# First trip of the context-projection loops peeled, and the output-path semaphores s_y and s_yd started from an offset

A Trainium2 kernel in raw Bass, reviewed for correctness before it was run.

## The reference

~~~python
import numpy as np
import jax
import jax.numpy as jnp
def _softmax(x, axis=-1):
    return jax.nn.softmax(x, axis=axis)
def _gelu(x):
    return jax.nn.gelu(x, approximate=True)
def _silu(x):
    return jax.nn.silu(x)
def _sigmoid(x):
    return jax.nn.sigmoid(x)
def _layernorm(x, axis=-1, eps=1e-05):
    m = jnp.mean(x, axis=axis, keepdims=True)
    v = jnp.var(x, axis=axis, keepdims=True)
    return (x - m) / jnp.sqrt(v + eps)
def _scatter_add(tgt, idx, src, axis=0):
    return tgt.at[idx].add(src)
def _segment_sum(src, seg, n):
    return jax.ops.segment_sum(src, seg, n)
kernel_name = 'mk_xattn_ffn_d2_seqx_r4_1ad2f1'
def setup_inputs(seed: int=0):
    np.random.seed(seed)
    _w = jnp.asarray
    def _rec_inputs():
        import jax
        import jax.numpy as jnp
        _rk = jax.random.key(seed)
        x = 7.22e-05 + 1 * jax.random.normal(jax.random.fold_in(_rk, 1), (32, 256, 256), jnp.float32)
        _lenS = 256 - jax.random.randint(jax.random.fold_in(_rk, 7), (32,), 0, max(1, 256 // 4) + 1, jnp.int32)
        _lenS2 = 77 - jax.random.randint(jax.random.fold_in(_rk, 8), (32,), 0, max(1, 77 // 4) + 1, jnp.int32)
        _ctx_768P = jax.random.normal(jax.random.fold_in(_rk, 11), (32, 16, 192), jnp.float32)
        _ctx_768c = jax.random.dirichlet(jax.random.fold_in(_rk, 511), 0.3 * jnp.ones((16,), jnp.float32), (32, 77))
        _ctx_768t = jnp.einsum('bsk,bkd->bsd', _ctx_768c, _ctx_768P)
        _ctx_768t = _ctx_768t * jax.lax.rsqrt(jnp.mean(jnp.square(_ctx_768t)) + 1e-12) * 0.953939
        ctx_768 = 2.09791e-05 + 1.00001 * (_ctx_768t + 0.3 * jax.random.normal(jax.random.fold_in(_rk, 611), (32, 77, 192), jnp.float32))
        return (x, ctx_768)
    x, ctx_768 = _rec_inputs()
    def _L0_xattn_setup():
        import jax, jax.numpy as jnp
        import numpy as np
        HEADS = 16
        DIM_HEAD = 64
        key = jax.random.key(seed)
        ks = jax.random.split(key, 7)
        B, Nq, Dq = (4, 512, 256)
        Nk, Dc = (256, 192)
        inner = HEADS * DIM_HEAD
        sq = 1.0 / np.sqrt(Dq)
        sc = 1.0 / np.sqrt(Dc)
        si = 1.0 / np.sqrt(inner)
        return {'x': jax.random.normal(ks[0], (B, Nq, Dq), dtype=jnp.float32), 'context': jax.random.normal(ks[1], (B, Nk, Dc), dtype=jnp.float32), 'Wq': jax.random.normal(ks[2], (Dq, inner), dtype=jnp.float32) * sq, 'Wk': jax.random.normal(ks[3], (Dc, inner), dtype=jnp.float32) * sc, 'Wv': jax.random.normal(ks[4], (Dc, inner), dtype=jnp.float32) * sc, 'Wo': jax.random.normal(ks[5], (inner, Dq), dtype=jnp.float32) * si, 'bo': jax.random.normal(ks[6], (Dq,), dtype=jnp.float32) * 0.01}
    _L0_xattn_all = _L0_xattn_setup()
    _L0_xattn_in = {k: v for k, v in _L0_xattn_all.items() if k in ('Wq', 'Wk', 'Wv', 'Wo', 'bo')}
    del _L0_xattn_all
    def _L0_ffn_setup():
        import jax, jax.numpy as jnp
        import numpy as np
        DIM = 256
        HIDDEN = 768
        SCALE = 1.0 / 127.0
        def _dequant(w_int, dtype):
            return w_int.astype(dtype) * jnp.asarray(SCALE, dtype)
        key = jax.random.key(seed)
        k_x, k_g, k_u, k_d = jax.random.split(key, 4)
        x = jax.random.normal(k_x, (4, 512, DIM), dtype=jnp.float32)
        w_gate = jax.random.randint(k_g, (HIDDEN, DIM), -127, 128, dtype=jnp.int32)
        w_up = jax.random.randint(k_u, (HIDDEN, DIM), -127, 128, dtype=jnp.int32)
        w_down = jax.random.randint(k_d, (DIM, HIDDEN), -127, 128, dtype=jnp.int32)
        return {'x': x, 'w_gate': w_gate, 'w_up': w_up, 'w_down': w_down}
    _L0_ffn_all = _L0_ffn_setup()
    _L0_ffn_in = {k: v for k, v in _L0_ffn_all.items() if k in ('w_gate', 'w_up', 'w_down')}
    del _L0_ffn_all
    def _L1_xattn_setup():
        import jax, jax.numpy as jnp
        import numpy as np
        HEADS = 16
        DIM_HEAD = 64
        key = jax.random.key(seed)
        ks = jax.random.split(key, 7)
        b, n, m = (2, 512, 256)
        query_dim, context_dim = (256, 192)
        inner = HEADS * DIM_HEAD
        s_q = 1.0 / np.sqrt(query_dim)
        s_c = 1.0 / np.sqrt(context_dim)
        s_i = 1.0 / np.sqrt(inner)
        return {'x': jax.random.normal(ks[0], (b, n, query_dim), jnp.float32), 'context': jax.random.normal(ks[1], (b, m, context_dim), jnp.float32), 'Wq': jax.random.normal(ks[2], (query_dim, inner), jnp.float32) * s_q, 'Wk': jax.random.normal(ks[3], (context_dim, inner), jnp.float32) * s_c, 'Wv': jax.random.normal(ks[4], (context_dim, inner), jnp.float32) * s_c, 'Wo': jax.random.normal(ks[5], (inner, query_dim), jnp.float32) * s_i, 'bo': jax.random.normal(ks[6], (query_dim,), jnp.float32) * 0.01}
    _L1_xattn_all = _L1_xattn_setup()
    _L1_xattn_in = {k: v for k, v in _L1_xattn_all.items() if k in ('Wq', 'Wk', 'Wv', 'Wo', 'bo')}
    del _L1_xattn_all
    def _L1_ffn_setup():
        import jax, jax.numpy as jnp
        import numpy as np
        INT8_MAX = 127.0
        def _absmax_scale(x, axes):
            amax = jnp.max(jnp.abs(x), axis=axes, keepdims=True)
            return jnp.maximum(amax, 1e-12) / INT8_MAX
        key = jax.random.key(seed)
        k1, k2 = jax.random.split(key)
        lhs = jax.random.normal(k1, (4, 2048, 256), dtype=jnp.float32)
        rhs = jax.random.normal(k2, (256, 256), dtype=jnp.float32)
        return {'lhs': lhs, 'rhs': rhs}
    _L1_ffn_all = _L1_ffn_setup()
    _L1_ffn_in = {k: v for k, v in _L1_ffn_all.items() if k in ('rhs',)}
    del _L1_ffn_all
    return {'x': x, 'ctx_768': ctx_768, 'L0_xattn_Wq': _L0_xattn_in['Wq'], 'L0_xattn_Wk': _L0_xattn_in['Wk'], 'L0_xattn_Wv': _L0_xattn_in['Wv'], 'L0_xattn_Wo': _L0_xattn_in['Wo'], 'L0_xattn_bo': _L0_xattn_in['bo'], 'L0_ffn_w_gate': _L0_ffn_in['w_gate'], 'L0_ffn_w_up': _L0_ffn_in['w_up'], 'L0_ffn_w_down': _L0_ffn_in['w_down'], 'L1_xattn_Wq': _L1_xattn_in['Wq'], 'L1_xattn_Wk': _L1_xattn_in['Wk'], 'L1_xattn_Wv': _L1_xattn_in['Wv'], 'L1_xattn_Wo': _L1_xattn_in['Wo'], 'L1_xattn_bo': _L1_xattn_in['bo'], 'L1_ffn_rhs': _L1_ffn_in['rhs']}
def reference(x, ctx_768, L0_xattn_Wq, L0_xattn_Wk, L0_xattn_Wv, L0_xattn_Wo, L0_xattn_bo, L0_ffn_w_gate, L0_ffn_w_up, L0_ffn_w_down, L1_xattn_Wq, L1_xattn_Wk, L1_xattn_Wv, L1_xattn_Wo, L1_xattn_bo, L1_ffn_rhs):
    import jax
    import jax.numpy as jnp
    def _L0_xattn_ref(x, context, Wq, Wk, Wv, Wo, bo):
        import jax, jax.numpy as jnp
        import numpy as np
        HEADS = 16
        DIM_HEAD = 64
        B, Nq, _ = x.shape
        Nk = context.shape[1]
        h, dh = (HEADS, DIM_HEAD)
        q = (x @ Wq).reshape(B, Nq, h, dh)
        k = (context @ Wk).reshape(B, Nk, h, dh)
        v = (context @ Wv).reshape(B, Nk, h, dh)
        scale = 1.0 / jnp.sqrt(jnp.asarray(dh, dtype=x.dtype))
        scores = jnp.einsum('bqhd,bkhd->bhqk', q, k) * scale
        attn = jax.nn.softmax(scores, axis=-1)
        out = jnp.einsum('bhqk,bkhd->bqhd', attn, v).reshape(B, Nq, h * dh)
        return out @ Wo + bo
    def _L0_ffn_ref(x, w_gate, w_up, w_down):
        import jax, jax.numpy as jnp
        import numpy as np
        DIM = 256
        HIDDEN = 768
        SCALE = 1.0 / 127.0
        def _dequant(w_int, dtype):
            return w_int.astype(dtype) * jnp.asarray(SCALE, dtype)
        wg = _dequant(w_gate, x.dtype)
        wu = _dequant(w_up, x.dtype)
        wd = _dequant(w_down, x.dtype)
        gate = jnp.einsum('bsd,hd->bsh', x, wg)
        up = jnp.einsum('bsd,hd->bsh', x, wu)
        h = jax.nn.silu(gate) * up
        return jnp.einsum('bsh,dh->bsd', h, wd)
    def _L1_xattn_ref(x, context, Wq, Wk, Wv, Wo, bo):
        import jax, jax.numpy as jnp
        import numpy as np
        HEADS = 16
        DIM_HEAD = 64
        b, n, _ = x.shape
        h, d = (HEADS, DIM_HEAD)
        scale = d ** (-0.5)
        q = (x @ Wq).reshape(b, n, h, d).transpose(0, 2, 1, 3)
        k = (context @ Wk).reshape(b, -1, h, d).transpose(0, 2, 1, 3)
        v = (context @ Wv).reshape(b, -1, h, d).transpose(0, 2, 1, 3)
        sim = jnp.einsum('bhid,bhjd->bhij', q, k) * scale
        attn = jax.nn.softmax(sim, axis=-1)
        out = jnp.einsum('bhij,bhjd->bhid', attn, v)
        out = out.transpose(0, 2, 1, 3).reshape(b, n, h * d)
        return out @ Wo + bo
    def _L1_ffn_ref(lhs, rhs):
        import jax, jax.numpy as jnp
        import numpy as np
        INT8_MAX = 127.0
        def _absmax_scale(x, axes):
            amax = jnp.max(jnp.abs(x), axis=axes, keepdims=True)
            return jnp.maximum(amax, 1e-12) / INT8_MAX
        lhs_scale = _absmax_scale(lhs, (2,))
        rhs_scale = _absmax_scale(rhs, (0,))
        q_lhs = jnp.clip(jnp.round(lhs / lhs_scale), -INT8_MAX, INT8_MAX).astype(jnp.int8)
        q_rhs = jnp.clip(jnp.round(rhs / rhs_scale), -INT8_MAX, INT8_MAX).astype(jnp.int8)
        acc = jax.lax.dot_general(q_lhs, q_rhs, (((2,), (0,)), ((), ())), preferred_element_type=jnp.int32)
        return acc.astype(jnp.float32) * lhs_scale * rhs_scale
    x = x + _L0_xattn_ref(_layernorm(x, axis=-1), ctx_768, L0_xattn_Wq, L0_xattn_Wk, L0_xattn_Wv, L0_xattn_Wo, L0_xattn_bo)
    x = x + _L0_ffn_ref(_layernorm(x, axis=-1), L0_ffn_w_gate, L0_ffn_w_up, L0_ffn_w_down)
    x = x + _L1_xattn_ref(_layernorm(x, axis=-1), ctx_768, L1_xattn_Wq, L1_xattn_Wk, L1_xattn_Wv, L1_xattn_Wo, L1_xattn_bo)
    x = x + _L1_ffn_ref(_layernorm(x, axis=-1), L1_ffn_rhs)
    return x
_drawn_inputs = setup_inputs
def setup_inputs(seed=0):
    import zlib
    import numpy as np
    out = dict(_drawn_inputs(seed))
    spreads = {}
    factors = {'L0_xattn_bo': 4.286,
     'L1_xattn_Wq': 8.0,
     'L1_xattn_Wk': 8.0,
     'L1_xattn_Wv': 8.0,
     'L1_xattn_Wo': 8.0,
     'L1_xattn_bo': 8.0,
     'L1_ffn_rhs': 3.421}
    for name, (base, spread) in spreads.items():
        noise = np.random.default_rng([zlib.crc32(name.encode()), seed]).standard_normal(out[name].shape)
        drawn = base * np.exp(spread * noise) if base else spread * noise
        out[name] = jnp.asarray(drawn.astype(out[name].dtype))
    for name, factor in factors.items():
        out[name] = (out[name] * factor).astype(out[name].dtype)
    return out
~~~

## The kernel before

This version passed the check below.

Parts that the change does not touch are left out, as marked.

~~~python
from contextlib import ExitStack
import numpy as np
import concourse.bass as bass
from concourse import mybir
ALU = mybir.AluOpType
ACT = mybir.ActivationFunctionType
F32 = mybir.dt.float32
F32R = mybir.dt.float32r
F16 = mybir.dt.float16
I32 = mybir.dt.int32
AX_X = mybir.AxisListType.X
P = 128
HEADS, DH = 16, 64
UNITS = 4
HPU = HEADS // UNITS
PPU = HPU // 2
EPS = 1e-5
INT8_MAX = 127.0
MAGIC = 1.5 * 2.0 ** 23
def xattn_ffn_kernel(nc, x, ctx, wq0, wk0, wv0, wo0, bo0, w_gate, w_up, w_down,
                     wq1, wk1, wv1, wo1, bo1, rhs, out):
    B, NQ, D = x.shape
    NK, DC = ctx.shape[1], ctx.shape[2]
    INNER = HEADS * DH
    HID = w_gate.shape[0]
    QT = NQ // P
    KT = D // P
    MT = INNER // P
    HC = HID // P
    DCR = DC - P
    TOK = B * NK
    GRP = 352
    NG = TOK // GRP
    SUB = [(0, P), (P, P), (2 * P, GRP - 2 * P)]
    assert NG * GRP == TOK and DCR == 64 and KT == 2 and QT == 2 and HC == 6
    NB = 2 * B
    G_SCALE = 0.5 / INT8_MAX
    FFN_SCALE = 0.5 / INT8_MAX ** 3
    stack = ExitStack()
    with stack:
        def sb(name, shape, dt, where=stack):
            return where.enter_context(nc.sbuf_tensor(name, shape, dt))
        def sem(name):
            return stack.enter_context(nc.semaphore(name))
        keys_d = [nc.dram_tensor(f"keys_{l}", (2, MT, P, TOK), F16).ap() for l in range(2)]
        vals_d = [nc.dram_tensor(f"vals_{l}", (2, TOK, INNER), F16).ap() for l in range(2)]
        mid_d = nc.dram_tensor("mid_x", (B, NQ, D), F32).ap()
# ... lines 48 to 61 left out
        psum = stack.enter_context(nc.psum_tensor("psum", [P, 8, 512], F32))
# ... lines 63 to 114 left out
        NI, NT = len(items), len(turned)
# ... lines 116 to 120 left out
        RJ = NI + NT
# ... lines 122 to 135 left out
        HALVES = INNER // 512
        KVL = MT + 3 * HALVES
        KVT = 2 * KVL
        RING = 4
# ... lines 140 to 158 left out
        with nc.Block() as block:
            @block.sync
            def _(sp):
# ... lines 162 to 177 left out
                        d = dst[:, 0:KT * D].rearrange("p (t d) -> p t d", d=D)
                        sp.dma_start(d, rhs.rearrange("(t p) d -> p t d", p=P)).then_inc(s_raw[j % 2], 16)
                for l, bo in enumerate((bo0, bo1)):
                    src = bo.rearrange("(o d) -> o d", o=1).to_broadcast([P, D])
                    sp.dma_start(bo_b[l][:, :], src).then_inc(s_bo, 16)
                def load_group(i):
                    for (t0, n), t in zip(SUB, range(3)):
                        rows = ctx_t[bass.ds(i * GRP + t0, n), :]
                        sp.dma_start(cx[0:n, t, 0:DC], rows).then_inc(s_cx, 16)
                        sp.dma_start(cx[0:n, t, DC:2 * P], rows[:, P:DC]).then_inc(s_cx, 16)
                load_group(0)
                def stores(i):
                    for l in range(2):
                        sp.wait_ge(s_kvf, RING + i * KVT + l * KVL + MT)
                        for part in range(2):
                            sp.dma_start(keys_d[l][part].rearrange("m p t -> p m t")[:, :, bass.ds(i * GRP, GRP)],
                                         ks[:, part, :, :]).then_inc(s_sk, 16)
                        sp.wait_ge(s_kvf, RING + i * KVT + (l + 1) * KVL)
                        for (t0, n), t in zip(SUB, range(3)):
                            for part in range(2):
                                sp.dma_start(vals_d[l][part, bass.ds(i * GRP + t0, n), :],
                                             vs[0:n, part, t, :]).then_inc(s_sv, 16)
                with sp.Fori(0, NG - 1) as i:
                    sp.wait_ge(s_ct, 2 * i + 2)
                    load_group(i + 1)
                    stores(i)
                stores(NG - 1)
                sp.wait_ge(s_sk, 16 * 4 * NG)
                sp.wait_ge(s_sv, 16 * 12 * NG)
            @block.gpsimd
            def _(pool):
                pool.memset(ident[:, :], 0.0).then_inc(s_z, 1)
                pool.memset(ident16[:, :], 0.0).then_inc(s_z, 1)
                pool.memset(half_neg[:, :], -0.5).then_inc(s_z, 1)
                pool.memset(eps[:, :], EPS).then_inc(s_z, 1)
                pool.wait_ge(s_z, 4)
                for t in (ident, ident16):
                    pool.affine_select(out=t[:, :], in_=t[:, :], compare_op=ALU.not_equal, fill=1.0, base=0,
                                       pattern=[[-1, P]], channel_multiplier=1).then_inc(s_z, 1)
            @block.scalar
            def _(act):
                for j, (_, hi, lo, scale, rows) in enumerate(items):
                    act.wait_ge(s_raw[j % 2], raw_need[j])
                    act.activation(hi, raw[:, j % 2, :], ACT.Copy, scale=scale).then_inc(s_wh, 1)
                for j, (_, blocks, outs) in enumerate(turned):
                    act.wait_ge(s_wt, j + 1)
                    for k in range(2):
                        o = outs[k]
                        src = psum[:, 2 * (j % 2) + k, 0:3 * P]
                        if len(o.shape) == 3:
                            src = src.rearrange("p (t d) -> p t d", d=P)
                        act.activation(o, src, ACT.Copy).then_inc(s_wte, 1)
                def group(i):
                    act.wait_ge(s_ct, 2 * i + 1)
                    act.wait_ge(s_kv, i * KVT)
                    act.activation(c0h[:, :], psum[:, 0, 0:GRP], ACT.Copy).then_inc(s_ch, 1)
                    act.wait_ge(s_ct, 2 * i + 2)
                    act.activation(c1t[DCR:P, :], psum[DCR:P, 1, 0:GRP], ACT.Copy).then_inc(s_ch, 1)
                    act.activation(c1[0:DCR, :], psum[0:DCR, 1, 0:GRP], ACT.Copy).then_inc(s_ch, 1)
                    for j, (l, kind, a, b) in enumerate(kv_tiles()):
                        rows, cols, place = kv_place(kind, a, b)
                        staging_free(act, i, l, kind, a, b)
                        act.wait_ge(s_kv, i * KVT + j + 1)
                        act.activation(place(0), psum[0:rows, 2 + j % RING, 0:cols], ACT.Copy).then_inc(s_kvh, 1)
                with act.Fori(0, NG) as i:
                    group(i)
            @block.vector
            def _(dve):
                for j, (_, hi, lo, scale, rows) in enumerate(items):
                    dve.wait_ge(s_wh, j + 1)
                    dve.scalar_tensor_tensor(out=lo, in0=raw[0:rows, j % 2, :], scalar=scale,
                                             in1=hi[0:rows, :].bitcast(F32), op0=ALU.mult,
                                             op1=ALU.subtract).then_inc(s_wl, 1)
                for j in range(NT):
                    dve.wait_ge(s_raw[(NI + j) % 2], raw_need[NI + j])
                    if j >= 2:
                        dve.wait_ge(s_wt, j - 1)
                    r = raw_f[j % 2]
                    dve.tensor_copy(r[:, :], raw[:, (NI + j) % 2, 0:HID].bitcast(I32)).then_inc(s_int, 1)
                dve.wait_ge(s_rt, 1)
                rt = psum[:, 4, :].rearrange("p (t d) -> p t d", d=D)
                dve.tensor_reduce(r_amax[:, :], rt, AX_X, ALU.max, apply_absolute_value=True).then_inc(s_rq, 1)
                dve.wait_ge(s_rq, 1)
                dve.tensor_scalar(r_scale[:, :], r_amax[:, :], 1e-12, 1.0 / INT8_MAX, ALU.max, ALU.mult).then_inc(s_rq, 1)
                dve.wait_ge(s_rq, 2)
                dve.reciprocal(r_inv[:, :], r_scale[:, :]).then_inc(s_rq, 1)
                dve.wait_ge(s_rq, 3)
# ... lines 265 to 267 left out
                dve.tensor_scalar(r_q2[:, :, :], r_q[:, :, :], -INT8_MAX, MAGIC, ALU.max, ALU.add).then_inc(s_rq, 1)
                dve.wait_ge(s_rq, 6)
                dve.tensor_scalar(r_q[:, :, :], r_q2[:, :, :], MAGIC, None, ALU.subtract).then_inc(s_rq, 1)
                dve.wait_ge(s_z, 6)
                for t in range(KT):
                    dve.tensor_scalar(r_sp[:, t, :], ident[:, :], 0.0, r_scale[:, t:t + 1], ALU.mult, ALU.add).then_inc(s_rq, 1)
                dve.wait_ge(s_rt, 2)
                dve.tensor_copy(rhs_q[:, :, :], psum[:, 5, :].rearrange("p (t d) -> p t d", d=D)).then_inc(s_rq, 1)
                dve.wait_ge(s_rt, 3)
                dve.tensor_copy(rhs_sb[:, :], psum[:, 6, 0:D]).then_inc(s_rq, 1)
                def group(i):
                    dve.wait_ge(s_ch, 3 * i + 1)
                    dve.tensor_tensor(c0l[:, :], psum[:, 0, 0:GRP], c0h[:, :].bitcast(F32),
                                      ALU.subtract).then_inc(s_cl, 1)
                    dve.wait_ge(s_ch, 3 * i + 3)
                    dve.tensor_tensor(c1[DCR:P, :], psum[DCR:P, 1, 0:GRP], c1t[DCR:P, :].bitcast(F32),
                                      ALU.subtract).then_inc(s_cl, 1)
                    for j, (l, kind, a, b) in enumerate(kv_tiles()):
                        rows, cols, place = kv_place(kind, a, b)
                        dve.wait_ge(s_kvh, i * KVT + j + 1)
                        dve.tensor_tensor(place(1), psum[0:rows, 2 + j % RING, 0:cols], place(0),
                                          ALU.subtract).then_inc(s_kvf, 1)
                with dve.Fori(0, NG) as i:
                    group(i)
            @block.tensor
            def _(pe):
                pe.wait_ge(s_z, 6)
                for j, (_, blocks, outs) in enumerate(turned):
                    pe.wait_ge(s_int, j + 1)
                    if j >= 2:
                        pe.wait_ge(s_wte, 2 * (j - 1))
                    for c0, bank, t in blocks:
                        last = pe.transpose(psum[:, 2 * (j % 2) + bank, t * P:(t + 1) * P],
                                            raw_f[j % 2][:, c0:c0 + P], ident[:, :])
                    last.then_inc(s_wt, 1)
                pe.wait_ge(s_raw[RJ % 2], raw_need[RJ])
                for t in range(KT):
                    for k in range(KT):
                        last = pe.transpose(psum[:, 4, t * D + k * P:t * D + (k + 1) * P],
                                            raw[:, RJ % 2, k * D + t * P:k * D + (t + 1) * P], ident[:, :])
                last.then_inc(s_rt, 1)
                pe.wait_ge(s_rq, 7)
                for k in range(KT):
                    for t in range(KT):
                        last = pe.transpose(psum[:, 5, k * D + t * P:k * D + (t + 1) * P],
# ... lines 313 to 320 left out
                pe.wait_ge(s_wl, NI)
                def group(i):
                    pe.wait_ge(s_cx, 96 * i + 96)
                    pe.wait_ge(s_cl, 2 * i)
# ... lines 325 to 327 left out
                                                ident[0:n, 0:n])
                        last.then_inc(s_ct, 1)
                    pe.wait_ge(s_cl, 2 * i + 2)
                    for j, (l, kind, a, b) in enumerate(kv_tiles()):
                        rows, cols, _ = kv_place(kind, a, b)
                        pe.wait_ge(s_kvf, i * KVT + j + 1)
                        o = psum[0:rows, 2 + j % RING, 0:cols]
                        if kind == "k":
                            w = slice(a * P, (a + 1) * P)
                            terms = [(kf_h[0][l][:, w], c0h[:, :]), (kf_h[0][l][:, w], c0l[:, :]),
                                     (kf_l[0][l][:, w], c0h[:, :]), (kf_h[1][l][:, w], c1[:, :]),
                                     (kf_l[1][l][0:DCR, w], c1[0:DCR, :])]
                        else:
                            w = slice(b * 512, (b + 1) * 512)
                            ts = slice(SUB[a][0], SUB[a][0] + rows)
                            terms = [(c0h[:, ts], kf_h[2][l][:, w]), (c0l[:, ts], kf_h[2][l][:, w]),
                                     (c0h[:, ts], kf_l[2][l][:, w]), (c1[:, ts], kf_h[3][l][:, w]),
                                     (c1[0:DCR, ts], kf_l[3][l][0:DCR, w])]
                        for q, (lhsT, r) in enumerate(terms):
                            last = pe.matmul(o, lhsT, r, start=(q == 0), stop=(q == len(terms) - 1))
                        last.then_inc(s_kv, 1)
                pe.sem_inc(s_kvf, RING)
                with pe.Fori(0, NG) as i:
                    group(i)
        early.close()
        x_in = sb("x_in", [P, QT, D], F32)
        x_res = sb("x_res", [P, QT, D], F32)
        xn = sb("xn", [P, QT, D], F32)
        xT_h = sb("xT_h", [P, KT, NQ], F32R)
        xT_l = sb("xT_l", [P, KT, NQ], F32R)
        st1 = sb("st1", [P, QT, 6], F32)
        mv1 = sb("mv1", [P, QT, 2], F32)
        rs1 = sb("rs1", [P, QT], F32)
        ve1 = sb("ve1", [P, QT], F32)
        kb = [sb(f"kb{u}", [P, 2, PPU, 2 * NK], F16) for u in range(UNITS)]
        vb = [sb(f"vb{u}", [NK, 2, HPU * DH], F16) for u in range(UNITS)]
        qT_h = sb("qT_h", [P, PPU, NQ], F16)
        qT_l = sb("qT_l", [P, PPU, NQ], F16)
        nmax = sb("nmax", [P, QT, HPU], F32)
        ex = sb("ex", [P, QT, HPU, NK], F32)
        den = sb("den", [P, QT, HPU], F32)
        rden = sb("rden", [P, QT, HPU], F32)
        pr = sb("pr", [P, QT, HPU, NK], F32)
        pT_h = sb("pT_h", [NK, HPU, NQ], F16)
        pT_l = sb("pT_l", [NK, HPU, NQ], F16)
# ... lines 373 to 396 left out
        SC = psum[:, 0:2, 0:HPU * NK]
        PT = psum[0:NK, 2:4, :].rearrange("p b (h q) -> p b h q", q=NQ)
        OV = psum[:, 4, :].rearrange("p (a q) -> p a q", q=NQ)
        OA = psum[:, 5, :].rearrange("p (t d) -> p t d", d=D)
        RG = [psum[:, 6 + i, :].rearrange("p (a q) -> p a q", q=NQ) for i in range(2)]
        s_kb = [sem(f"s_kb{u}") for u in range(UNITS)]
        s_vb = [sem(f"s_vb{u}") for u in range(UNITS)]
        s_x, s_xr = sem("s_x"), sem("s_xr")
        s_y = sem("s_y")
        s_st, s_mv, s_ve, s_rs, s_xn = (sem(f"s_{a}") for a in ("st", "mv", "ve", "rs", "xn"))
        s_xt, s_xh, s_xl = sem("s_xt"), sem("s_xh"), sem("s_xl")
# ... lines 408 to 416 left out
        s_g, s_th, s_sg, s_hf, s_hh, s_hl = (sem(f"s_{a}") for a in ("g", "th", "sg", "hf", "hh", "hl"))
        s_d, s_yd = sem("s_d"), sem("s_yd")
        s_am, s_ls, s_li, s_qa, s_qb, s_qi = (sem(f"s_{a}") for a in ("am", "ls", "li", "qa", "qb", "qi"))
        s_qt, s_qe = sem("s_qt"), sem("s_qe")
# ... lines 421 to 423 left out
        y_dst = [mid_d.rearrange("b (t p) d -> b p t d", p=P), out.rearrange("b (t p) d -> b p t d", p=P)]
        def as_f16(bank):
            return bank[:, 0, :].bitcast(F16).rearrange("p (k q) -> p k q", q=NQ)
        def batch_of(ap, b):
            return ap[bass.ds(b, 1)].rearrange("o p t d -> (o p) t d")
        def bodies(eng, body):
            body(0, None, 0, 0)
            with eng.Fori(1, B - 1) as h:
                body(h, 0, 0, 0)
            body(B - 1, 0, 0, 1)
            body(B, 0, 1, 1)
            with eng.Fori(B + 1, NB - 1) as h:
                body(h, 1, 1, 1)
            body(NB - 1, 1, 1, None)
            body(NB, 1, None, None)
        with nc.Block() as block:
            @block.sync
            def _(sp):
                def load_keys(u, at, l):
                    cols = bass.ds(at, NK)
                    for part in range(2):
                        for a in range(2):
                            src = keys_d[l][part, u * PPU:(u + 1) * PPU, a * DH:(a + 1) * DH].rearrange(
                                "m p k -> p m k")[:, :, cols]
                            sp.dma_start(kb[u][a * DH:(a + 1) * DH, part, :, a * NK:(a + 1) * NK],
                                         src).then_inc(s_kb[u], 16)
                def load_values(u, at, l):
                    src = vals_d[l].rearrange("r k c -> k r c")[bass.ds(at, NK), :,
                                                               u * HPU * DH:(u + 1) * HPU * DH]
                    sp.dma_start(vb[u][:, :, :], src).then_inc(s_vb[u], 16)
                def load_x(dst, s, b, l):
                    sp.dma_start(dst, batch_of(x_src[l], b)).then_inc(s, 16)
                def ready(e):
                    return e if isinstance(e, int) else sp.snap(e)
                sp.wait_ge(s_kz, UNITS)
                load_x(x_in[:, :, :], s_x, 0, 0)
                for u in range(UNITS):
                    load_keys(u, 0, 0)
                for u in range(UNITS - 1):
                    load_values(u, 0, 0)
                def body(h, lt, lh, ln):
                    n = UNITS * h
                    if lt is not None:
                        b_tail = ready(h - 1 - lt * B)
                    if lh is not None:
                        b_own = ready(h - lh * B)
                        at_own = ready((h - lh * B) * NK)
                    if ln is not None:
                        b_next = ready(h + 1 - ln * B)
                        at_next = ready((h + 1 - ln * B) * NK)
                    if lh is not None:
                        if lt is not None:
                            sp.wait_ge(s_pv, n)
                        load_values(UNITS - 1, at_own, lh)
                    for u in range(UNITS):
                        if ln is not None:
                            if u == 0:
                                if ln == 1:
                                    sp.wait_ge(s_y, 16 * (h + 2 - B))
                                sp.wait_ge(s_xn, QT * (h + 1))
                                load_x(x_in[:, :, :], s_x, b_next, ln)
                            sp.wait_ge(s_s, n + u + 1)
                            load_keys(u, at_next, ln)
                            if u > 0:
                                sp.wait_ge(s_pv, n + u)
                                load_values(u - 1, at_next, ln)
                        if u == 1 and lh is not None:
                            if lh == 1:
                                sp.wait_ge(s_y, 16 * (h + 1 - B))
                            if lt is not None:
                                sp.wait_ge(s_x1, h)
                            load_x(x_res[:, :, :], s_xr, b_own, lh)
                    if lt is not None:
                        sp.wait_ge(s_yd, QT * h)
                        sp.dma_start(batch_of(y_dst[lt], b_tail), y[:, :, :]).then_inc(s_y, 16)
                bodies(sp, body)
                sp.wait_ge(s_y, 16 * NB)
            @block.tensor
            def _(pe):
                def turn(dst, src):
                    for k in range(KT):
                        for t in range(QT):
                            last = pe.transpose(dst[:, k, t * P:(t + 1) * P], src[:, t, k * P:(k + 1) * P],
                                                (ident if src.dtype == F32 else ident16)[:, :])
                    return last
                def scores(n, u):
                    pe.wait_ge(s_ql, n + 1)
                    pe.wait_ge(s_e, n)
                    for t in range(QT):
                        for a in range(PPU):
                            o = SC[:, t, a * 2 * NK:(a + 1) * 2 * NK]
                            ts = slice(t * P, (t + 1) * P)
                            terms = [(qT_h, 0), (qT_h, 1), (qT_l, 0)]
                            for q, (w, part) in enumerate(terms):
                                last = pe.matmul(o, w[:, a, ts], kb[u][:, part, a, :], start=(q == 0), stop=(q == 2))
                    last.then_inc(s_s, 1)
                def turn_probabilities(n):
                    pe.wait_ge(s_p, n + 1)
                    pe.wait_ge(s_pl, 2 * n)
# ... lines 523 to 556 left out
                                hd = 2 * a + b
                                last = pe.matmul(OV[b * DH:(b + 1) * DH, a, :], vb[u][:, part, hd * DH:(hd + 1) * DH],
                                                 pp[:, hd, :], start=(q == 0), stop=(q == 2))
                    last.then_inc(s_pv, 1)
                def gate_up(p, c, o):
                    for a, w in ((0, wgT), (1, wuT)):
                        terms = [(k, xx) for k in range(KT) for xx in (x2T_h, x2T_l)]
                        for q, (k, xx) in enumerate(terms):
                            last = pe.matmul(o[:, a, :], w[:, k, c * P:(c + 1) * P], xx[:, k, :], start=(q == 0),
                                             stop=(q == len(terms) - 1))
                    last.then_inc(s_g, 1)
                def down(t, o):
                    terms = [(c, hh) for c in range(HC) for hh in (hT_h, hT_l)]
                    for q, (c, hh) in enumerate(terms):
                        last = pe.matmul(o[:, 0, :], hh[:, c, t * P:(t + 1) * P], wdT[:, c, :], start=(q == 0),
                                         stop=(q == len(terms) - 1))
                    last.then_inc(s_d, 1)
                def quantised(t, o):
                    for k in range(KT):
                        last = pe.matmul(o[:, 0, :], qiT[:, k, t * P:(t + 1) * P], rhs_q[:, k, :], start=(k == 0),
                                         stop=(k == KT - 1))
                    last.then_inc(s_a1, 1)
                pe.wait_ge(s_xn, QT)
                turn(RG[0], xn).then_inc(s_xt, 1)
                pe.wait_ge(s_xl, 1)
                queries(0, 0, 0, RG[1])
                def body(h, lt, lh, ln):
                    n = UNITS * h
                    held = []
                    def bank(s, value):
                        if len(held) >= 2:
                            pe.wait_ge(*held[-2])
                        elif lt is not None:
                            pe.wait_ge(s_yd, QT * (h - 1))
                        held.append((s, value))
                        return RG[(len(held) - 1) % 2]
                    def next_queries(u):
                        if lh is not None and (u < UNITS - 1 or ln is not None):
                            if u == UNITS - 1:
                                pe.wait_ge(s_xl, h + 2)
                            queries(n + u + 1, (u + 1) % UNITS, lh if u < UNITS - 1 else ln,
                                    bank(s_ql, n + u + 2))
                    p = h - 1
                    pf = p
                    if lt == 1:
                        pf = p - B
                    for u in range(UNITS):
                        own = lh if u > 0 else lt
                        if lh is not None:
                            pe.wait_ge(s_kb[u], 64 * (h + 1))
                            scores(n + u, u)
                        if own is not None:
                            turn_probabilities(n + u - 1)
                        if u == 2 and lt == 0:
                            pe.wait_ge(s_x2, QT * (p + 1))
                            turn(bank(s_x2l, pf + 1), x2).then_inc(s_xt2, 1)
                        if u == 2 and lt == 1:
                            pe.wait_ge(s_qi, pf + 1)
                            turn(as_f16(bank(s_qe, pf + 1)), q_i).then_inc(s_qt, 1)
                        next_queries(u)
                        two_back = lh if u > 1 else lt
                        if two_back is not None and not (lt is None and u < 2):
                            project(n + u - 2, (u - 2) % UNITS, two_back)
                        if own is not None:
                            weigh_values(n + u - 1, (u - 1) % UNITS, 16 * ((h if u == 0 else h + 1)))
                        if u == 2 and ln is not None and lh is not None:
                            pe.wait_ge(s_xn, QT * (h + 2))
                            turn(bank(s_xl, h + 2), xn).then_inc(s_xt, 1)
                        if lt == 0 and u >= 2:
                            if u == 2:
                                pe.wait_ge(s_x2l, pf + 1)
                            for c in (range(0, 3) if u == 2 else range(3, HC)):
                                gate_up(p, c, bank(s_hf, HC * pf + c + 1))
                            if u == 3:
                                pe.wait_ge(s_hl, HC * (pf + 1))
                                for t in range(QT):
                                    down(t, bank(s_yd, QT * p + t + 1))
                        if lt == 1 and u == 3:
                            pe.wait_ge(s_qe, pf + 1)
                            for t in range(QT):
                                quantised(t, bank(s_ya, QT * pf + t + 1))
                bodies(pe, body)
            @block.scalar
            def _(act):
                def high(dst, src):
                    return act.activation(dst, src, ACT.Copy)
                act.wait_ge(s_xt, 1)
                high(xT_h[:, :, :], RG[0]).then_inc(s_xh, 1)
                act.wait_ge(s_q, 1)
                high(qT_h[:, :, :], RG[1]).then_inc(s_qh, 1)
                def body(h, lt, lh, ln):
                    n, p = UNITS * h, h - 1
                    pf = p - B if lt == 1 else p
                    place = -1
                    def bank():
                        nonlocal place
                        place += 1
                        return RG[place % 2]
                    for u in range(UNITS):
# ... lines 656 to 670 left out
                        if u == 2 and lt == 0:
                            act.wait_ge(s_xt2, pf + 1)
                            high(x2T_h[:, :, :], bank()).then_inc(s_x2h, 1)
                        if u == 2 and lt == 1:
                            bank()
                        if lh is not None and (u < UNITS - 1 or ln is not None):
                            act.wait_ge(s_q, n + u + 2)
                            high(qT_h[:, :, :], bank()).then_inc(s_qh, 1)
                        if own is not None:
                            act.wait_ge(s_pv, m + 1)
                            high(oT_h[:, :, :], OV).then_inc(s_oh, 1)
                        if u == 2 and ln is not None and lh is not None:
                            act.wait_ge(s_xt, h + 2)
                            high(xT_h[:, :, :], bank()).then_inc(s_xh, 1)
                        if lt == 0 and u >= 2:
                            for c in (range(0, 3) if u == 2 else range(3, HC)):
                                k = HC * pf + c
                                act.wait_ge(s_g, k + 1)
                                act.activation(th[:, c % 2, :], bank()[:, 0, :], ACT.Tanh,
                                               scale=G_SCALE).then_inc(s_th, 1)
                                if c > 0:
# ... lines 692 to 698 left out
            def _(dve):
# ... lines 700 to 723 left out
                def body(h, lt, lh, ln):
                    n, p = UNITS * h, h - 1
                    pf = p - B if lt == 1 else p
                    place = -1
                    def bank():
                        nonlocal place
                        place += 1
                        return RG[place % 2]
                    for u in range(UNITS):
# ... lines 733 to 762 left out
                        if u == 2 and lt == 0:
                            dve.wait_ge(s_x2h, pf + 1)
                            low(x2T_l[:, :, :], bank(), x2T_h[:, :, :]).then_inc(s_x2l, 1)
                        if u == 2 and lt == 1:
                            dve.wait_ge(s_qt, pf + 1)
                            dve.tensor_copy(qiT[:, :, :], as_f16(bank())).then_inc(s_qe, 1)
                        if lh is not None and (u < UNITS - 1 or ln is not None):
                            dve.wait_ge(s_qh, n + u + 2)
                            low(qT_l[:, :, :], bank(), qT_h[:, :, :]).then_inc(s_ql, 1)
                        if u == 1 and lh is not None and ln is not None:
                            dve.wait_ge(s_x, 16 * (h + 2))
# ... lines 774 to 797 left out
                                dve.wait_ge(s_qa, QT * (pf + 1))
                                dve.tensor_scalar(q_b[:, :, :], q_a[:, :, :], -INT8_MAX, MAGIC, ALU.max,
                                                  ALU.add).then_inc(s_qb, 1)
                                dve.wait_ge(s_qb, pf + 1)
                                dve.tensor_scalar(q_i[:, :, :], q_b[:, :, :], MAGIC, None,
                                                  ALU.subtract).then_inc(s_qi, 1)
                        if u == 2 and ln is not None and lh is not None:
                            dve.wait_ge(s_xh, h + 2)
                            low(xT_l[:, :, :], bank(), xT_h[:, :, :]).then_inc(s_xl, 1)
                        if lt == 0 and u >= 2:
                            for c in (range(0, 3) if u == 2 else range(3, HC)):
                                k = HC * pf + c
                                o = bank()
                                dve.wait_ge(s_th, k + 1)
                                dve.scalar_tensor_tensor(out=sg[:, c % 2, :], in0=th[:, c % 2, :], scalar=1.0,
                                                         in1=o[:, 0, :], op0=ALU.add, op1=ALU.mult).then_inc(s_sg, 1)
                                dve.wait_ge(s_sg, k + 1)
                                if c >= 2:
                                    dve.wait_ge(s_hl, k - 1)
                                dve.tensor_tensor(hf[:, c % 2, :], o[:, 1, :], sg[:, c % 2, :],
                                                  ALU.mult).then_inc(s_hf, 1)
                            if u == 3:
                                dve.wait_ge(s_y, 16 * p)
                                for t in range(QT):
                                    dve.wait_ge(s_d, QT * pf + t + 1)
                                    dve.scalar_tensor_tensor(out=y[:, t, :], in0=bank()[:, 0, :], scalar=FFN_SCALE,
                                                             in1=x1[:, t, :], op0=ALU.mult,
                                                             op1=ALU.add).then_inc(s_yd, 1)
                        if lt == 1 and u == 3:
                            for t in range(QT):
                                dve.wait_ge(s_a1, QT * pf + t + 1)
                                dve.scalar_tensor_tensor(out=ya[:, t, :], in0=bank()[:, 0, :],
                                                         scalar=lsc[:, t:t + 1], in1=rhs_sb[:, :], op0=ALU.mult,
                                                         op1=ALU.mult).then_inc(s_ya, 1)
                            dve.wait_ge(s_y, 16 * p)
                            for t in range(QT):
                                dve.wait_ge(s_ya, QT * pf + t + 1)
                                dve.tensor_tensor(y[:, t, :], ya[:, t, :], x1[:, t, :], ALU.add).then_inc(s_yd, 1)
                bodies(dve, body)
            @block.gpsimd
            def _(pool):
                for u in range(UNITS):
                    pool.memset(kb[u][:, :, :, :], 0.0).then_inc(s_kz, 1)
                def inverse_deviation(mv, ve, rs, s_mv_, s_ve_, s_rs_, g):
                    pool.wait_ge(s_mv_, QT * (g + 1))
                    pool.tensor_tensor(ve[:, :], mv[:, :, 1], eps[:, :], ALU.add).then_inc(s_ve_, 1)
                    pool.wait_ge(s_ve_, g + 1)
                    pool.tensor_tensor(rs[:, :], ve[:, :], half_neg[:, :], ALU.pow).then_inc(s_rs_, 1)
                inverse_deviation(mv1, ve1, rs1, s_mv, s_ve, s_rs, 0)
                def body(h, lt, lh, ln):
                    n, p = UNITS * h, h - 1
                    pf = p - B if lt == 1 else p
                    for u in range(UNITS):
                        if u == 1 and lt is not None:
                            inverse_deviation(mv2, ve2, rs2, s_mv2, s_ve2, s_rs2, p)
                        if lh is not None:
                            pool.wait_ge(s_r, n + u + 1)
# ... lines 855 to 870 left out
_INS = ['x', 'ctx_768', 'L0_xattn_Wq', 'L0_xattn_Wk', 'L0_xattn_Wv', 'L0_xattn_Wo', 'L0_xattn_bo',
        'L0_ffn_w_gate', 'L0_ffn_w_up', 'L0_ffn_w_down', 'L1_xattn_Wq', 'L1_xattn_Wk', 'L1_xattn_Wv',
        'L1_xattn_Wo', 'L1_xattn_bo', 'L1_ffn_rhs']
_OUTS = [((32, 256, 256), 'float32')]
def kernel(**inputs):
    import numpy as _np
    import concourse.bacc as _bacc
    from concourse import mybir as _mybir
    from concourse.bass_utils import run_bass_kernel_spmd as _run
    nc = _bacc.Bacc("TRN2", target_bir_lowering=False, num_devices=1)
    arrays, args = {}, []
    for name in _INS:
        a = _np.ascontiguousarray(inputs[name])
        arrays[f"in_{name}_dram"] = a
        args.append(nc.dram_tensor(f"in_{name}_dram", a.shape, _mybir.dt.from_np(a.dtype), kind="ExternalInput").ap())
    for i, (shape, dtype) in enumerate(_OUTS):
        dt = _mybir.dt.from_np(_np.dtype(dtype))
        args.append(nc.dram_tensor(f"out_{i}_dram", shape, dt, kind="ExternalOutput").ap())
# ... lines 889 to 892 left out
~~~

## The change

The first group of the key/value projection phase is issued as straight code on each engine that loops over groups, and the hardware loops then start at 1. In the main phase `s_y` starts at 16 and `s_yd` at `QT`, through one `sem_inc` each, and every wait on them moves up by the same amount. No wait inside a runtime loop then has to compare against zero. The work, its order and its buffers stay as they were.

~~~diff
--- before.py
+++ after.py
@@ -196,12 +196,15 @@
                         for (t0, n), t in zip(SUB, range(3)):
                             for part in range(2):
                                 sp.dma_start(vals_d[l][part, bass.ds(i * GRP + t0, n), :],
                                              vs[0:n, part, t, :]).then_inc(s_sv, 16)
-                with sp.Fori(0, NG - 1) as i:
+                def next_group(i):
                     sp.wait_ge(s_ct, 2 * i + 2)
                     load_group(i + 1)
                     stores(i)
+                next_group(0)
+                with sp.Fori(1, NG - 1) as i:
+                    next_group(i)
                 stores(NG - 1)
                 sp.wait_ge(s_sk, 16 * 4 * NG)
                 sp.wait_ge(s_sv, 16 * 12 * NG)
             @block.gpsimd
@@ -238,9 +241,10 @@
                         rows, cols, place = kv_place(kind, a, b)
                         staging_free(act, i, l, kind, a, b)
                         act.wait_ge(s_kv, i * KVT + j + 1)
                         act.activation(place(0), psum[0:rows, 2 + j % RING, 0:cols], ACT.Copy).then_inc(s_kvh, 1)
-                with act.Fori(0, NG) as i:
+                group(0)
+                with act.Fori(1, NG) as i:
                     group(i)
             @block.vector
             def _(dve):
                 for j, (_, hi, lo, scale, rows) in enumerate(items):
@@ -286,9 +290,10 @@
                         rows, cols, place = kv_place(kind, a, b)
                         dve.wait_ge(s_kvh, i * KVT + j + 1)
                         dve.tensor_tensor(place(1), psum[0:rows, 2 + j % RING, 0:cols], place(0),
                                           ALU.subtract).then_inc(s_kvf, 1)
-                with dve.Fori(0, NG) as i:
+                group(0)
+                with dve.Fori(1, NG) as i:
                     group(i)
             @block.tensor
             def _(pe):
                 pe.wait_ge(s_z, 6)
@@ -346,9 +351,10 @@
                         for q, (lhsT, r) in enumerate(terms):
                             last = pe.matmul(o, lhsT, r, start=(q == 0), stop=(q == len(terms) - 1))
                         last.then_inc(s_kv, 1)
                 pe.sem_inc(s_kvf, RING)
-                with pe.Fori(0, NG) as i:
+                group(0)
+                with pe.Fori(1, NG) as i:
                     group(i)
         early.close()
         x_in = sb("x_in", [P, QT, D], F32)
         x_res = sb("x_res", [P, QT, D], F32)
@@ -454,8 +460,9 @@
                 def load_x(dst, s, b, l):
                     sp.dma_start(dst, batch_of(x_src[l], b)).then_inc(s, 16)
                 def ready(e):
                     return e if isinstance(e, int) else sp.snap(e)
+                sp.sem_inc(s_y, 16)
                 sp.wait_ge(s_kz, UNITS)
                 load_x(x_in[:, :, :], s_x, 0, 0)
                 for u in range(UNITS):
                     load_keys(u, 0, 0)
@@ -478,9 +485,9 @@
                     for u in range(UNITS):
                         if ln is not None:
                             if u == 0:
                                 if ln == 1:
-                                    sp.wait_ge(s_y, 16 * (h + 2 - B))
+                                    sp.wait_ge(s_y, 16 * (h + 3 - B))
                                 sp.wait_ge(s_xn, QT * (h + 1))
                                 load_x(x_in[:, :, :], s_x, b_next, ln)
                             sp.wait_ge(s_s, n + u + 1)
                             load_keys(u, at_next, ln)
@@ -488,17 +495,17 @@
                                 sp.wait_ge(s_pv, n + u)
                                 load_values(u - 1, at_next, ln)
                         if u == 1 and lh is not None:
                             if lh == 1:
-                                sp.wait_ge(s_y, 16 * (h + 1 - B))
+                                sp.wait_ge(s_y, 16 * (h + 2 - B))
                             if lt is not None:
                                 sp.wait_ge(s_x1, h)
                             load_x(x_res[:, :, :], s_xr, b_own, lh)
                     if lt is not None:
-                        sp.wait_ge(s_yd, QT * h)
+                        sp.wait_ge(s_yd, QT * (h + 1))
                         sp.dma_start(batch_of(y_dst[lt], b_tail), y[:, :, :]).then_inc(s_y, 16)
                 bodies(sp, body)
-                sp.wait_ge(s_y, 16 * NB)
+                sp.wait_ge(s_y, 16 * (NB + 1))
             @block.tensor
             def _(pe):
                 def turn(dst, src):
                     for k in range(KT):
@@ -575,8 +582,9 @@
                     for k in range(KT):
                         last = pe.matmul(o[:, 0, :], qiT[:, k, t * P:(t + 1) * P], rhs_q[:, k, :], start=(k == 0),
                                          stop=(k == KT - 1))
                     last.then_inc(s_a1, 1)
+                pe.sem_inc(s_yd, QT)
                 pe.wait_ge(s_xn, QT)
                 turn(RG[0], xn).then_inc(s_xt, 1)
                 pe.wait_ge(s_xl, 1)
                 queries(0, 0, 0, RG[1])
@@ -586,9 +594,9 @@
                     def bank(s, value):
                         if len(held) >= 2:
                             pe.wait_ge(*held[-2])
                         elif lt is not None:
-                            pe.wait_ge(s_yd, QT * (h - 1))
+                            pe.wait_ge(s_yd, QT * h)
                         held.append((s, value))
                         return RG[(len(held) - 1) % 2]
                     def next_queries(u):
                         if lh is not None and (u < UNITS - 1 or ln is not None):
@@ -629,9 +637,9 @@
                                 gate_up(p, c, bank(s_hf, HC * pf + c + 1))
                             if u == 3:
                                 pe.wait_ge(s_hl, HC * (pf + 1))
                                 for t in range(QT):
-                                    down(t, bank(s_yd, QT * p + t + 1))
+                                    down(t, bank(s_yd, QT * (p + 1) + t + 1))
                         if lt == 1 and u == 3:
                             pe.wait_ge(s_qe, pf + 1)
                             for t in range(QT):
                                 quantised(t, bank(s_ya, QT * pf + t + 1))
@@ -816,9 +824,9 @@
                                     dve.wait_ge(s_hl, k - 1)
                                 dve.tensor_tensor(hf[:, c % 2, :], o[:, 1, :], sg[:, c % 2, :],
                                                   ALU.mult).then_inc(s_hf, 1)
                             if u == 3:
-                                dve.wait_ge(s_y, 16 * p)
+                                dve.wait_ge(s_y, 16 * (p + 1))
                                 for t in range(QT):
                                     dve.wait_ge(s_d, QT * pf + t + 1)
                                     dve.scalar_tensor_tensor(out=y[:, t, :], in0=bank()[:, 0, :], scalar=FFN_SCALE,
                                                              in1=x1[:, t, :], op0=ALU.mult,
@@ -828,9 +836,9 @@
                                 dve.wait_ge(s_a1, QT * pf + t + 1)
                                 dve.scalar_tensor_tensor(out=ya[:, t, :], in0=bank()[:, 0, :],
                                                          scalar=lsc[:, t:t + 1], in1=rhs_sb[:, :], op0=ALU.mult,
                                                          op1=ALU.mult).then_inc(s_ya, 1)
-                            dve.wait_ge(s_y, 16 * p)
+                            dve.wait_ge(s_y, 16 * (p + 1))
                             for t in range(QT):
                                 dve.wait_ge(s_ya, QT * pf + t + 1)
                                 dve.tensor_tensor(y[:, t, :], ya[:, t, :], x1[:, t, :], ALU.add).then_inc(s_yd, 1)
                 bodies(dve, body)
~~~

## The check

The check is the build for the chip, then a run in the instruction-level simulator with its race detector on. The run must end, and the outputs must be finite and agree with the reference within bounds. The ways it can end:

A. it passes
B. a data race: two accesses to the same memory (SBUF, PSUM or DRAM) that nothing orders, a PSUM bank conflict among them
C. a semaphore race: a wait that different increments can meet, or an increment or clear that is not ordered with a wait and can change what the wait sees
D. deadlock or hang: instructions wait on each other for ever, whether the build finds the cycle, the simulator stops, or the run times out
E. NaN or inf turns up in an output or on the way
F. wrong values: finite, but they differ from the reference by more than the check allows
G. a read of memory that was never written or still holds another tile's data, or an access out of bounds
H. the build refuses the kernel: no space, an operand or instruction that the hardware rules do not allow, or a check of the builder such as low-precision accumulation
I. the chip stops the program with an error

## The review, before the run

**`s_yd`, the riskiest count.** Two engines now increment it: PE once by `QT` = 2 (`pe.sem_inc(s_yd, QT)`), and DVE twice per tail.
- Entering body h, the tails of bodies 1..h-1 have given 2(h-1), so the total is 2h. The PE ring wait `pe.wait_ge(s_yd, QT * h)` asks for exactly that. At h=1 it asks for 2, which PE itself supplied earlier in its own program.
- After tail p = h-1 the total is 2(h+1). The store waits for `QT * (h + 1)`, so at h=1 it needs 4 = 2 + 2.
- `bank(s_yd, QT * (p + 1) + t + 1)` counts 2 + 2p + t + 1, which is the DVE increment for row tile t.

Could the two sources arrive in either order? No. DVE's first `s_yd` increment follows `s_d`, which PE raises after its `sem_inc`. The passing version already does this with `pe.sem_inc(s_kvf, RING)`, DVE increments, and waits on both PE and SP.

**`s_y`.** SP adds 16, then each of the NB = 64 stores adds 16.
- DVE waits for `16 * (p + 1)` before it overwrites `y`: 16 at p=0 (the `sem_inc`), 32 at p=1 (store 0 landed). Store p is issued only after DVE passes that wait and raises `s_yd`, so only one store is in flight. Partial counts from a later store cannot fill an earlier wait.
- Reloading `mid_d` for layer 1: at h = B-1 the `x_in` load waits for 16*(h+3-B) = 32, so batch 0 is stored. At h = B the `x_res` load waits for 16*(h+2-B) = 32, the same batch. Later trips advance by 16.
- The last wait is 16*65 = 1040, and the total is 16 + 64*16 = 1040. Other semaphores go higher (`s_kb` to 4096), so range is no concern.

**A compute-side increment on a DMA semaphore.** This place deserves the least trust. The Trainium skill's page "DMA: Bandwidth & Descriptors" advises a dedicated semaphore that is 0 at first DMA use, with waits at multiples of 16. `sp.sem_inc(s_y, 16)` departs from the first part. Every wait is still a multiple of 16, and the increment precedes every store in SP's program, so the arithmetic and order hold. Only a strict builder or detector rule could object. No such rule appears in the code shown.

**Peeled loops.** NG = 2464/352 = 7.
- SP runs `next_group(0)`, trips 1..5, then `stores(6)`, with `load_group(0)` in front: seven loads and seven stores. The totals `16 * 4 * NG` and `16 * 12 * NG` still match.
- ACT, DVE and PE each run `group(0)`, then 1..6.
- All counts are absolute functions of i, so the seam carries no state. `kv_tiles()` is called anew in each group.
- Peeling produces constant waits of 0, such as `pe.wait_ge(s_cl, 2 * i)`. The old code already issued `pe.wait_ge(s_e, n)` with n = 0 in `body(0, ...)`, so these build.
- Constant `bass.ds` offsets were already built by `load_group(0)` and `stores(NG - 1)`. `staging_free` now also receives an integer; its body is not shown, but its use suggests simple store counts.

**Reuse of buffers.**
- `cx` for group 1 is loaded after `s_ct` ≥ 2, when PE has finished transposing group 0.
- The projection ring still has its RING credits on `s_kvf`.
- `y` and the RG banks keep the same orderings, shifted by the offset on both sides.

**Unseen waits.** A wait on `s_y` or `s_yd` in an omitted line would now be one trip too weak. Every visible use was shifted consistently, including both DVE branches and the PE held list. The omitted DVE code for `x1` has no evident need for such a wait, since in each body between the first and the last PE's ring wait orders it through later work.

**Shapes, dtypes, numerics, space.** No tile, operand or arithmetic changes. The additional code is one group per engine.

Chances: A 85, B 3, C 4, D 3, E 0.5, F 1, G 0.5, H 2.5, I 0.5.

Forecast: A.

## The result

The version passed the check.

## Which parts matter

Each of these was run through the same check:

- the change without its part at lines 350 to 482 (from `with pe.Fori(0, NG) as i:`) of the kernel before: deadlocked ("DeadlockException: Deadlock detected! / simulate(): machine quiescent with 48 timeline(s) still parked — deadlock: /   core 0 I-1880: parked on DeviceAcquire { device: Engine { engine: PE, component: WAIT_STAGE }, role: OTHER, parts: DeviceParts { mask: 65535, mode: 0 } }")
- the change without its part at lines 492 to 500 (from `sp.wait_ge(s_y, 16 * (h + 1 - B))`) of the kernel before: read memory that it had not written, or went out of bounds ("RuntimeError: Attempt to read data for sbuf tensor y (id: 106) accessed memory that's potentially conflicting with /   - wv0_l0 (line 42, ")
- the change without its part at lines 633 to 832 (from `down(t, bank(s_yd, QT * p + t + 1))`) of the kernel before: failed with a data race ("RaceCondition: Single-core race (core 0) / WRITE(y) without proper synchronization with prior op READ(y) that updates s_y to 1008, but this WRITE only waited on s_y >= 992. The prior op is SDMA packets on HWDGE queue of SP (qSPDynamicHW) engines 0,1,2,3,4,5,6,7,8,9,10,11,12,13,14,15 (#1650 on engine 0). / Prior Instruction I-1762 :  SP DMACopy out=[dt.float32@out_0_dram_set:R[SP_tmp_1760][[256, 128], [32768, 2], [1, 256]], R64[SP_bcreg1_lo:SP_bcreg1_hi]] in=[dt.float32@y_set:[[512, 128], [256, 2], [1, 256]], R64[SP_bcreg1_lo:SP_bcreg1_hi]] queue=qSPDynam")

## Why

The change adds a starting credit to two semaphores and moves every visible wait on them up by that credit. It holds because each visible wait still names the same event as before. Three runs with parts left out show what happens when the two sides disagree.

**The credit on `s_y`.** SP runs `sp.sem_inc(s_y, 16)` before any store, and the store in body h then raises `s_y` to 16(h + 1). DVE's `dve.wait_ge(s_y, 16 * (p + 1))`, with p = h - 1, therefore means that the store of the previous tail has landed. At p = 0 the credit alone satisfies it.

The first left-out run drops this credit, together with PE's peel and the shift of the `x_in` wait. In code order, DVE in body 1 has its `s_y` wait before the writes of `y` that raise `s_yd`. SP in body 1 has `sp.wait_ge(s_yd, QT * (h + 1))` before the store that raises `s_y`. DVE then waits for 16 with `s_y` at 0. SP waits for 4 with `s_yd` at 2, from PE's credit. Each needs the other, and that run deadlocked.

The part of the message shown names only one instruction, parked on PE's wait stage, out of 48 parked timelines. PE's own `pe.wait_ge(s_yd, QT * h)`, which asks for 4 in body 2, would be consistent with it, but the message does not identify the wait. PE's peel is unlikely to contribute, since `group(i)` counts absolutely from i; that piece alone was not run.

**The store of `y`.** SP must wait for `QT * (h + 1)`, which is PE's 2 plus two DVE increments per tail. With lines 492 to 500 left as before, the store in body 1 waits only for 2. PE's credit satisfies that whether or not DVE has written `y`. The run stopped on a read of `y` that still conflicted with `wv0_l0`, a tensor that held those bytes earlier.

**Overwriting `y`.** With lines 633 to 832 left as before, DVE waits one store too early. In the report the unfinished reader raises `s_y` to 1008 = 16·63, which is the store in body 62. The writer waited for 992 = 16·62, so p = 62 and it is in body 63. The new wait at p = 62 is 1008, exactly the missing store. Why this pair was reported and not an earlier one with the same shortfall is not settled.

**Reloads for layer 1.** Batch b is stored in body b + 1, which raises `s_y` to 16(b + 2). The `x_res` wait `16 * (h + 2 - B)` and the `x_in` wait `16 * (h + 3 - B)` match that for batches h - B and h + 1 - B. The final wait of 16·65 equals the credit plus 64 stores.

**The credit on `s_yd`.** Without `pe.sem_inc(s_yd, QT)` and with the other lines new, PE's first ring wait in body 1 would need 2 from a tail that PE has not yet fed. By the counts that hangs; not run.

**The peeled loops.** NG is 7. SP, ACT, DVE and PE each run trip 0 as straight code and the loops from 1, with the same count formulas. The pass supports this. No run isolates the peels on SP, ACT or DVE.

The left-out runs test groups of lines, so they do not show that each single line is needed. They also do not show that the offset was needed at all, since the kernel before passed without it.

## On a chip

The simulator pass leaves open how a chip treats `s_y`, which now holds 16 when its first DMA uses it: the Trainium skill's page "DMA: Bandwidth & Descriptors" says that a DMA semaphore must be 0 at first DMA use. Every wait on it is still a multiple of 16, and by the code only one store of `y` is in flight at a time, but no chip run is shown.

## The review in hindsight

The forecast was right. The deciding step was to write each total as credit plus completions and compare it with every wait: 4 = 2 + 2 for the first store, 16(p + 1) for the reuse of `y`, and 1040 at the end. Two of the left-out runs broke at the first two of those places; the message of the deadlocked run does not identify its wait, and no run broke at the last count. It also saw that `s_yd` has two incrementing engines and closed their order through `s_d`.

One gap: it counted `bank(s_yd, QT * (p + 1) + t + 1)` correctly but did not say that this value is never waited on. `bank` waits on `held[-2]` and only records the new pair. The two `down` calls are the last users of `held` in their body, and `held` starts empty in the next one, so those recorded values are never waited on. What orders the `down` banks is the `s_hf` pair ahead of them, and then `pe.wait_ge(s_yd, QT * h)` in the next body. The gap did not affect the forecast.

## What to carry to other kernels

When a semaphore is given a starting credit, restate each wait as the event it must follow and recompute it as credit plus completions, on every engine that waits. A wait left at the old value can be met too early, because the credit stands in for a completion that has not happened: here that gave a read of an unwritten buffer in one run and an overwrite not ordered after a store in another. A shifted wait without its credit gave a deadlock in the third. For a semaphore that DMAs raise, such as `s_y`, the rule quoted under On a chip speaks against a starting credit at all, so a simulator pass is not a reason to copy that part.
